# A change to a kernel

A Trainium2 kernel in raw Bass. Each change is traced through the code before it is run; then its result is given, and at the end why.

## The inputs

From the reference program:

~~~python
kernel_name = 'mk_gnn_preln_d4_gnn_r16_f1f02d'
~~~

The reference program's inputs, by name, type and shape:

~~~text
x: float32 [6250, 128]
src: int32 [100000]
dst: int32 [100000]
edge_attr_128: float32 [100000, 128]
edge_type_2: int32 [100000]
edge_type_200: int32 [100000]
L0_gnn_W1: float32 [128, 128]
L0_gnn_W2: float32 [128, 128]
L0_gnn_W3: float32 [128, 128]
L0_gnn_re_attention_weight: float32 [200]
L0_gnn_u: float32 [384]
L0_gnn_en_weight: float32 [128, 128]
L0_gnn_re_weight: float32 [128, 128]
L0_gnn_re_specific_attention: float32 [128]
L1_gnn_W: float32 [128, 128]
L1_gnn_att_src: float32 [8, 16]
L1_gnn_att_dst: float32 [8, 16]
L1_gnn_bias: float32 [128]
L2_gnn_w_self_W: float32 [128, 128]
L2_gnn_w_self_b: float32 [128]
L2_gnn_w_nei_W: float32 [128, 128]
L2_gnn_w_edge_W: float32 [128, 128]
L3_gnn_W_data: float32 [128, 128]
L3_gnn_b_data: float32 [128]
L3_gnn_W_control: float32 [128, 128]
L3_gnn_b_control: float32 [128]
L3_gnn_W_self: float32 [128, 128]
L3_gnn_b_self: float32 [128]
~~~

## The kernel

This version passes the check below. Parts that the changes do not touch are left out, as marked.

~~~python
from contextlib import ExitStack
import concourse.bass as bass
from concourse import mybir
ALU = mybir.AluOpType
ACT = mybir.ActivationFunctionType
F32 = mybir.dt.float32
BF16 = mybir.dt.bfloat16
I32 = mybir.dt.int32
I16 = mybir.dt.int16
AX_X = mybir.AxisListType.X
RMAX = bass.bass_isa.ReduceOp.max
RADD = bass.bass_isa.ReduceOp.add
N = 6250
D = 128
E = 100000
NREL = 200
EP, EC = 125, 800
NT = 49
NP = NT * 128
NW = 25
WN = 256
NT0 = E // 128 + NW
NTL = (E + NW * 142) // 128
NTB = 7
TG, TJ = 16, 51
BIG = 1.0e30
# ... lines 27 to 29 left out
class Queues:
# ... lines 31 to 37 left out
    def wait(self, eng, *tokens):
        for tok in tokens:
            if tok is None:
                continue
            if isinstance(tok, list):
                self.wait(eng, *tok)
                continue
            sem, value = tok
            key = id(sem)
            if self.seen[eng].get(key, 0) >= value:
                continue
            self.seen[eng][key] = value
            self.items[eng].append(lambda e, s=sem, v=value: e.wait_ge(s, v))
    def op(self, eng, fn, *tokens):
        self.wait(eng, *tokens)
        self.count[eng] += 1
        sem = self.sem[eng]
        self.items[eng].append(lambda e: fn(e).then_inc(sem, 1))
        return (sem, self.count[eng])
    def quiet(self, eng, fn, *tokens):
        self.wait(eng, *tokens)
        self.items[eng].append(fn)
    def dma(self, eng, sem, fn, *tokens):
        self.wait(eng, *tokens)
        self.dcount[id(sem)] = self.dcount.get(id(sem), 0) + 16
        self.items[eng].append(lambda e: fn(e).then_inc(sem, 16))
        return (sem, self.dcount[id(sem)])
    def now(self, eng):
        return (self.sem[eng], self.count[eng])
def program(nc, x, src, dst, edge_attr_128, edge_type_2, edge_type_200,
            W1, W2, W3, relw, u, en_w, re_w, re_att,
            gW, att_src, att_dst, gbias,
            w_self_W, w_self_b, w_nei_W, w_edge_W,
            W_data, b_data, W_control, b_control, W_self, b_self, out, stop_at=99):
    ctx = ExitStack()
    with ctx:
        def sb(name, shape, dt=F32):
            return ctx.enter_context(nc.sbuf_tensor(name, shape, dt))
        def sem(name):
            return ctx.enter_context(nc.semaphore(name))
        def dram(name, shape, dt=F32):
            return nc.dram_tensor(name, shape, dt).ap()
# ... lines 80 to 86 stand in the diff
        IDX0 = sb("IDX0", [128, NTB * 128], I32)
        KEY0 = sb("KEY0", [128, NTB * 128])
        WE0 = sb("WE0", [128, NTB * 128])
        SC1 = sb("SC1", [128, NTB * 128])
        SC2 = sb("SC2", [128, NTB * 128])
        IDX1 = sb("IDX1", [128, NTB * 128], I32)
        KEY1 = sb("KEY1", [128, NTB * 128])
        OH = sb("OH", [128, 4, WN])
        OHB = sb("OHB", [128, 4, WN], BF16)
        OHT = sb("OHT", [128, 4, WN], BF16)
        WTAB0 = sb("WTAB0", [1, NTB * 128], I16)
        WTAB1 = sb("WTAB1", [1, NTB * 128], I16)
        IOTA = sb("IOTA", [128, WN])
        IOTAB = sb("IOTAB", [128, WN], BF16)
        IOI = sb("IOI", [128, WN], I32)
        IDENT = sb("IDENT", [128, 128])
        IDENTB = sb("IDENTB", [128, 128], BF16)
        TRI = sb("TRI", [128, 128])
        ONES = sb("ONES", [128, 128])
        BD = sb("BD", [128, 8])
        WT = sb("WT", [128, 12, 128])
        RHS1 = sb("RHS1", [128, 144])
        ADC = sb("ADC", [128, 16])
        COLS = sb("COLS", [128, 16])
        RELB = sb("RELB", [128, NREL])
        BIAS1 = sb("BIAS1", [128, D])
        ROWS = sb("ROWS", [1, 512])
        AD3 = sb("AD3", [128, 50, 24], BF16)
        ST = sb("ST", [128, 640])
        SI = sb("SI", [128, 64], I32)
        RDEG = sb("RDEG", [128, NT])
        CUM0 = sb("CUM0", [128, NW])
        PS = [ctx.enter_context(nc.psum_tensor(f"PS{i}", [128, 512], F32)) for i in range(8)]
        TAB = [dram(f"TAB{i}", (NP, D)) for i in range(3)]
        TABQ = dram("TABQ", (NP, 132))
# ... lines 122 to 128 stand in the diff
        RECA = dram("RECA", (E, 2), I32)
        RECB = dram("RECB", (E, 2), I32)
        EA = dram("EA", (E, D))
        TW0 = dram("TW0", (NTB, 128), I16)
        TW1 = dram("TW1", (NTB, 128), I16)
        TBT = dram("TBT", (NTB, 128), I32)
        KFD = dram("KFD", (128, NTB * 128))
        I3D = dram("I3D", (128, NTB * 128), I32)
        ATTD = dram("ATTD", (128, NW * WN))
        q = Queues({n: sem(f"e_{n}") for n in ("v", "a", "t", "p", "s")})
        s_in = [sem(f"in{i}") for i in range(40)]
        s_g = [sem(f"g{i}") for i in range(34)]
        s_h = [sem(f"h{i}") for i in range(16)]
        s_m = [sem(f"m{i}") for i in range(24)]
        s_r0, s_r1 = sem("r0"), sem("r1")
        s_fin = sem("fin")
        s_join = sem("join")
        def V(fn, *w):
            return q.op("v", fn, *w)
        def A(fn, *w):
            return q.op("a", fn, *w)
        def T(fn, *w):
            return q.op("t", fn, *w)
        def P(fn, *w):
            return q.op("p", fn, *w)
        def vv():
            return q.now("v")
        def VC(fn, *w):
            return q.op("v", fn, q.now("v"), *w)
# ... lines 158 to 162 left out
        c0 = P(lambda e: e.memset(IDENT[:, :], 0.0))
        c1 = P(lambda e: e.memset(TRI[:, :], 0.0))
        c_ones = P(lambda e: e.memset(ONES[:, :], 1.0))
        c2 = P(lambda e: e.memset(BD[:, :], 1.0))
        c_id = affine(IDENT[:, :], ALU.not_equal, 1.0, [[-1, 128]], 1, 0, c2)
        c_tri = affine(TRI[:, :], ALU.is_ge, 1.0, [[-1, 128]], 1, 0, c2)
        c3 = affine(BD[:, :], ALU.is_ge, 0.0, [[-16, 8]], 1, 0, c2)
        c_bd = affine(BD[:, :], ALU.is_ge, 0.0, [[16, 8]], -1, 15, c3)
        c4 = P(lambda e: e.iota(IOI[:, :], pattern=[[1, WN]], base=0, channel_multiplier=0))
        c_tt = P(lambda e: e.iota(SI[:, 0:NTB], pattern=[[128, NTB]], base=0, channel_multiplier=1))
        c5 = P(lambda e: e.tensor_copy(IOTA[:, :], IOI[:, :]), c4)
        c_io = P(lambda e: e.tensor_copy(IOTAB[:, :], IOI[:, :]), c4)
        c_idb = P(lambda e: e.tensor_copy(IDENTB[:, :], IDENT[:, :]), c_id)
# ... lines 176 to 202 left out
        l_gb = load(26, BIAS1[:, :], gbias.rearrange("(a n) -> a n", a=1).to_broadcast([128, D]), eng="a")
# ... lines 204 to 219 left out
        def cst(eng, *toks):
            q.wait(eng, *toks)
        def place(key, nb, padded, msk, scn, pos, posi, w0, tot_out, work, base_out=None):
# ... lines 223 to 280 left out
        t_v1 = VC(lambda e: e.tensor_tensor(v1, v1, wi, ALU.bitwise_or))
# ... lines 282 to 291 left out
        def general():
# ... lines 293 to 341 left out
            q.wait("s", prev[0], prev[1], w1)
            ends = {n: q.now(n) for n in q.names if q.count[n]}
            for n in q.names:
                for m, tok in ends.items():
                    q.wait(n, tok)
# ... lines 347 to 354 left out
        for n in ("v", "t", "p", "s"):
            q.wait(n, t_flag, t_pos0, d_v1 if n == "s" else None)
# ... lines 357 to 438 left out
        q.wait("s", d3)
# ... lines 440 to 451 left out
        KR = [HN[:, 0:49, :].rearrange("p a b -> p (a b)")[:, k * 896:(k + 1) * 896].rearrange("p (b l) -> p b l", l=128) for k in range(5)]
# ... lines 453 to 492 left out
        d_kf = q.dma("s", s_in[31], lambda e: e.dma_start(KFD, WE0[:, :]), e1)
        e1 = columns(IDX1, KR[1], t_dec, (2, 3), e1)
        t_i3 = columns(IDX0, KR[2], t_dec, (0, 1), e1)
# ... lines 496 to 498 left out
        def window(e, n, tab, t):
            key = n
            if key not in wregs:
                wregs[key] = [e.alloc_register(f"w_{n}_{i}") for i in range(8)]
            if t % 8 == 0:
                e.load(wregs[key], tab[0:1, t:t + 8])
            return e.snap(wregs[key][t % 8], min_val=0, max_val=NW - 1)
        GD = GR[:, 0:32 * 128].rearrange("p (a d) -> p a d", d=128)
        def run_gather(acc, tab, table, idx, key, wgt, ready, extra=None, n=NTL):
# ... lines 508 to 515 left out
        def sum_pass(acc, tab, fetch, key, wgt, ready, extra, mm, n=NTL):
# ... lines 517 to 535 left out
                        def go(e):
                            w = window(e, "v", tab, t)
                            sl = acc[:, bass.ds(w * WN, WN)]
                            return e.tensor_tensor(sl, sl, PS[t % 4][:, 0:WN], ALU.add)
# ... lines 540 to 548 left out
        def attr_sp(e):
# ... lines 550 to 552 left out
            for which in (0, 1):
                with (e.If_eq(r, 0) if which == 0 else e.Else()):
                    table = edge_attr_128 if which == 0 else EA
                    for t in range(NTL):
# ... lines 557 to 562 left out
                        e.dma_start(GD[:, s, :], table[bass.ds(v, 128), :]).then_inc(s_h[s], 16)
        q.wait("s", t_i3)
# ... lines 565 to 606 left out
            def go(k0, k1, toks):
                for a in range(k0, k1, 4):
                    b = min(a + 4, k1)
                    bank = PS[6 + (a // 4) % 2]
                    for k in range(a, b):
                        mt = T(lambda e, k=k, a=a, bank=bank: e.transpose(
                            bank[:, (k - a) * 128:(k - a + 1) * 128], HN[:, k, 0:128], IDENT[:, :]),
                            toks[k], ev.get(a // 4 - 2))
                    ev[a // 4] = A(lambda e, a=a, b=b, bank=bank: e.activation(
                        dst_t[:, a * 128:b * 128], bank[:, 0:(b - a) * 128], ACT.Relu), mt, *w)
                    for k in range(a, b):
                        outs[k] = ev[a // 4]
# ... lines 619 to 625 left out
        ACC = RA[:, 0:NW * WN]
        z0 = V(lambda e: e.memset(RA[:, NP:NW * WN], 0.0), t_c1)
        tr, ht = transposer(ACC, t_c1, t_v1, d_v1)
        HF = HN[:, :, 0:128]
        tab_tok = []
# ... lines 631 to 635 left out
        ht = list(ht.values())
# ... lines 637 to 664 left out
        t_ = V(lambda e: e.tensor_copy(U3B, COLS[:, 2:3].to_broadcast([128, 128])), l_u, t_e0)
# ... lines 666 to 713 left out
        RET = ST[:, 500:628]
# ... lines 715 to 733 left out
        NG = -(-NT0 // GS)
        S0, QE = SC1, SC2
        MG, FG, ZG = ST[:, 0:80], ST[:, 80:160], ST[:, 160:240]
        GM, SW = ST[:, 240:320], ST[:, 320:352]
        MR = ST[0:1, 352:356]
# ... lines 739 to 743 left out
        pe_t, gat, ohb, oh0, mm0, ad0, lasts0, exp_t, fac_t = {}, {}, {}, {}, {}, {}, {}, {}, {}
# ... lines 745 to 751 left out
            def go(e):
                w = window(e, "v", WTAB0, t)
                return e.scalar_tensor_tensor(out=junk[:, t % 2, :], in0=IOTA[:, :], scalar=KEY0[:, t:t + 1],
                                              in1=PB[:, bass.ds(w * WN, WN)], op0=ALU.is_equal, op1=ALU.mult,
                                              accum_out=S0[:, t:t + 1])
# ... lines 757 to 772 left out
        def stage4(g):
            sl = group_of(g)
            V(lambda e: e.tensor_tensor(QE[:, sl], QE[:, sl], WE0[:, sl], ALU.add), vv(), t_z0)
        def stage5(g):
            sl = group_of(g)
            t_ = V(lambda e: e.tensor_reduce(GM[:, g:g + 1], QE[:, sl], AX_X, ALU.max), vv())
            st_m[g] = T(lambda e: e.matmul(PS[4 + g % 2][0:1, 0:128], GM[:, g:g + 1], IDENT[:, :],
                                           start=True, stop=True), t_, st_b.get(g - 2))
        def stage6(g):
            t_ = V(lambda e: e.tensor_reduce(MR[:, g % 4:g % 4 + 1], PS[4 + g % 2][0:1, 0:128], AX_X, ALU.max),
# ... lines 783 to 785 left out
        def stage7(g):
            sl = group_of(g)
            if g == 0:
                t_ = V(lambda e: e.tensor_copy(MG[:, 0:1], PS[6][:, 0:1]), st_m[0], vv())
            else:
                t_ = V(lambda e: e.tensor_tensor(MG[:, g:g + 1], MG[:, g - 1:g], PS[6 + g % 2][:, 0:1], ALU.max),
# ... lines 792 to 795 left out
        def stage8(g):
            sl = group_of(g)
            t_ = V(lambda e: e.tensor_scalar(QE[:, sl], QE[:, sl], MG[:, g:g + 1], None, ALU.subtract), vv())
# ... lines 799 to 808 left out
        def add0(t):
            g = t // GS
            first = t % GS == 0
            def go(e):
                w = window(e, "v2", WTAB0, t)
                sl = ACC[:, bass.ds(w * WN, WN)]
                if first:
                    return e.scalar_tensor_tensor(out=sl, in0=sl, scalar=FG[:, g:g + 1], in1=PS[t % 4][:, 0:WN],
                                                  op0=ALU.mult, op1=ALU.add)
                return e.tensor_tensor(sl, sl, PS[t % 4][:, 0:WN], ALU.add)
# ... lines 819 to 823 left out
        for t in range(NT0 + GS + LAG + 4):
# ... lines 825 to 827 left out
            for k, fn in enumerate(stages):
                g, r = divmod(t - GS - at[k], GS)
                if r == 0 and 0 <= g < NG:
                    fn(g)
# ... lines 832 to 835 left out
        d_l0 = ad0[NT0 - 1]
        MX = MG[:, NG - 1:NG]
        VC(lambda e: e.tensor_scalar(GM[:, 0:NG], MG[:, 0:NG], MX, None, ALU.subtract), q.now("a"))
        t_ = A(lambda e: e.activation(GM[:, 0:NG], GM[:, 0:NG], ACT.Exp), vv())
        VC(lambda e: e.tensor_tensor(ZG[:, 0:NG], ZG[:, 0:NG], GM[:, 0:NG], ALU.mult), t_)
        VC(lambda e: e.tensor_reduce(COLS[:, 12:13], ZG[:, 0:NG], AX_X, ALU.add))
        t_z = P(lambda e: e.partition_all_reduce(COLS[:, 13:14], COLS[:, 12:13], 128, RADD), vv())
        VC(lambda e: e.tensor_scalar(RC[:, 0:NG], IOTA[:, 0:NG], float(GS), None, ALU.mult))
        for w in range(NW):
            VC(lambda e, w=w: e.tensor_scalar(RC[:, 128:128 + NG], RC[:, 0:NG], CUM0[:, w:w + 1], None, ALU.is_lt))
            VC(lambda e, w=w: e.tensor_tensor(RC[:, 256:256 + NG], RC[:, 128:128 + NG], GM[:, 0:NG], ALU.mult))
# ... lines 847 to 878 stand in the diff
        t_ = VC(lambda e: e.tensor_copy(RET, PS[0][:, 0:128]), m)
        m = T(lambda e: e.matmul(PS[1][:, 0:16], RET, ADC[:, :], start=True, stop=True), t_, t_adc)
        V(lambda e: e.tensor_copy(RHS1[:, 128:144], PS[1][:, 0:16]), m)
        t_rhs = V(lambda e: e.tensor_copy(RHS1[:, 0:128], WT[:, iGW, :]))
        evt, mtt = {}, {}
        def pre1_t(k0, k1):
            for k in range(k0, k1):
                g = k // 4
                mtt[k] = T(lambda e, k=k, g=g: e.transpose(
                    PS[4 + g % 2][:, (k % 4) * 128:(k % 4 + 1) * 128], ACC[:, k * 128:(k + 1) * 128], IDENT[:, :]),
                    d_l0, evt.get(g - 2))
# ... lines 890 to 897 left out
        tr, ht = transposer(ACC)
        ev, evk = {}, {}
        cnt_g = [0]
        tab_tok = []
        def post1(k0, k1, toks):
            tr(k0, k1, toks)
            for a in range(k0, k1, 3):
# ... lines 905 to 912 left out
                ev[g] = A(lambda e, a=a, b=b, bank=bank: e.activation(
                    HN[:, a:b, :], bank[:, 0:(b - a) * 144].rearrange("p (a b) -> p a b", b=144), ACT.Copy), mt_)
            tab_tok.append(store_rows(TABG, HN[:, :, 0:136], s_m[11], k0, k1, ev[g]))
        norm_pipe(pre1, post1, pre_t=pre1_t)
        t_hw = ev[max(ev)]
        d_g = tab_tok[-1]
        t_x1 = evt[12]
        AR = ST[:, 0:NT * 8].rearrange("p (t h) -> p t h", h=8)
        AF = RC[:, 0:NT * 8].rearrange("p (t h) -> p t h", h=8)
        V(lambda e: e.memset(AD3[:, :, :], 0.0), t_rhs)
        VC(lambda e: e.tensor_copy(AR, HN[:, :, 136:144]), t_hw)
        for k in range(3):
            part = AD3[:, 0:NT, 8 * k:8 * k + 8]
            VC(lambda e, part=part: e.tensor_copy(part, AR))
            if k < 2:
# ... lines 928 to 1172 stand in the diff
        VC(lambda e: e.tensor_tensor(SN[2], SN[0], SN[1], ALU.max))
        VC(lambda e: e.tensor_tensor(SN[0], SN[0], SN[2], ALU.subtract))
        VC(lambda e: e.tensor_tensor(SN[1], SN[1], SN[2], ALU.subtract))
        A(lambda e: e.activation(SN[3], SN[0], ACT.Exp), vv())
        t_ = A(lambda e: e.activation(SN[4], SN[1], ACT.Exp))
        VC(lambda e: e.tensor_tensor(n8[5], DEN, n8[3], ALU.mult), t_)
        VC(lambda e: e.tensor_tensor(SN[5], SN[5], SN[4], ALU.add))
        VC(lambda e: e.reciprocal(SN[6], SN[5]))
        VC(lambda e: e.tensor_tensor(SN[3], SN[3], SN[6], ALU.mult))
        VC(lambda e: e.tensor_tensor(SN[4], SN[4], SN[6], ALU.mult))
        def h16(v):
            return v.unsqueeze(2).to_broadcast([128, NT * 8, 16])
        S4 = SUMS.rearrange("p t (h c) -> p t h c", c=16)
        H4 = HN[:, :, 0:128].rearrange("p t (h c) -> p t h c", c=16)
        t_n = vv()
# ... lines 1188 to 1201 left out
        HT = RA[:, 0:NP]
        tr, ht = transposer(HT, t_wtr)
        tab_tok = []
# ... lines 1205 to 1208 left out
        ht = list(ht.values())
        d_t2 = tab_tok[-1]
        AG = RB[:, 0:NW * WN]
# ... lines 1212 to 1218 left out
        def own_term(t):
# ... lines 1220 to 1222 left out
            sl = slice(k * 128, (k + 1) * 128)
# ... lines 1224 to 1253 left out
        tr, ht = transposer(HT)
        cst("t", l_b2, l_b3, l_b4)
        ev = {}
# ... lines 1257 to 1286 left out
        q.wait("v", z7, ev2[12])
# ... lines 1288 to 1303 left out
        q.wait("s", outs[-1])
# ... lines 1305 to 1331 left out
def kernel(**inputs):
# ... lines 1333 to 1338 left out
    for name in _INS:
        a = _np.ascontiguousarray(inputs[name])
        arrays[f"in_{name}_dram"] = a
        args.append(nc.dram_tensor(f"in_{name}_dram", a.shape, _mybir.dt.from_np(a.dtype), kind="ExternalInput").ap())
    for i, (shape, dtype) in enumerate(_OUTS):
        dt = _mybir.dt.from_np(_np.dtype(dtype))
        args.append(nc.dram_tensor(f"out_{i}_dram", shape, dt, kind="ExternalOutput").ap())
# ... lines 1346 to 1348 left out
~~~

## The check

Each version is built for the chip and then run in the instruction-level simulator with its race detector on. The run must end, and the outputs must be finite and agree with the reference within bounds. A version can fail by a data race, a semaphore race, a deadlock, NaN or inf, wrong values, a read of memory that it has not written, or a refusal by the build. The simulator fills memory that was never written with NaN and refuses most reads of bytes that still belong to an earlier tile. The race detector takes semaphore waits and drains, with what follows from them, as order. Queue order serves between TensorE's matmuls and transposes, except in the row-tile case below; on another engine it does not order a compute instruction's write after an earlier compute instruction's read, whatever the distance. It also counts as data races, when nothing orders them, two engines on one PSUM bank and 32-partition quadrant, reads included; two matmuls from different row tiles of one tiling mode into one bank and quadrant; and two Pool instructions in which different Q7 cores both read or both write the same 16 partitions, the cores being counted from each operand's start partition. A wait on an engine's compute instruction covers its earlier compute instructions. Most reads of SBUF or PSUM bytes last written under another tensor's name are refused, padding included.

## Change 1, to the kernel above

~~~diff
--- before.py
+++ after.py
@@ -80,7 +80,7 @@
         XS = sb("XS", [128, NT, D])
         HN = sb("HN", [128, NT, 144])
         RA = sb("RA", [128, 6528])
-        RB = sb("RB", [128, NW * 290])
+        RB = sb("RB", [128, NW * 292])
         RC = sb("RC", [128, 6528])
         RING = sb("RING", [128, 34, 145])
         GR = RING[:, :, :].rearrange("p a b -> p (a b)")
@@ -122,7 +122,6 @@
         TABG = dram("TABG", (NP, 136))
         TAB2 = dram("TABN", (NP, D))
         TAB3 = dram("TABM", (2 * NP, D))
-        SPB = dram("SPB", (128, NTL, 136))
         REC0 = dram("REC0", (NTB * 128 * 128, 1), I32)
         REC1 = dram("REC1", (E + 128, 1), I32)
         RECX = dram("RECX", (E // 16 + 1, 128), I32)
@@ -847,32 +846,6 @@
             VC(lambda e, w=w: e.tensor_reduce(SW[:, w:w + 1], RC[:, 256:256 + NG], AX_X, ALU.max))
         VC(lambda e: e.reciprocal(COLS[:, 14:15], COLS[:, 13:14]), t_z)
         t_sw = VC(lambda e: e.tensor_scalar(SW[:, 0:NW], SW[:, 0:NW], COLS[:, 14:15], None, ALU.mult))
-        def two_phase_a(table, wd, idx, gs, nring, spill, ready, per_tile, per_group, s_sp):
-            RG = GR[:, 0:nring * wd].rearrange("p (a d) -> p a d", d=wd)
-            free = {}
-            t0 = 0
-            groups = []
-            while t0 < NTL:
-                t1 = min(t0 + gs, (t0 // TJ + 1) * TJ if gs == 17 else NTL, NTL)
-                groups.append((t0, t1))
-                t0 = t1
-            ngr = nring // gs
-            toks = {}
-            lasts = []
-            for gi, (a, b) in enumerate(groups):
-                base = (gi % ngr) * gs
-                for t in range(a, b):
-                    s = base + t - a
-                    toks[t] = q.dma("p", s_g[s], lambda e, s=s, t=t: e.indirect_dma_start(
-                        RG[:, s, :], None, table, bass.IndirectOffsetOnAxis(ap=idx[:, t:t + 1], axis=0)),
-                        ready, free.get(gi - ngr))
-                    per_tile(t)
-                gt = [toks[t] for t in range(a, b)]
-                d = q.dma("s", s_sp[gi % ngr], lambda e, a=a, b=b, base=base: e.dma_start(
-                    spill[:, a:b, :], RG[:, base:base + b - a, :]), gt)
-                free[gi] = [d, per_group(gi, a, b, RG[:, base:base + b - a, :], gt)]
-                lasts.append(d)
-            return lasts[-ngr:]
         V(lambda e: e.tensor_scalar(ADC[:, 0:8], BD[:, :], COLS[:, 4:5], None, ALU.mult), l_as, c_bd, c_idb)
         t_adc = V(lambda e: e.tensor_scalar(ADC[:, 8:16], BD[:, :], COLS[:, 5:6], None, ALU.mult), l_ad)
         m = T(lambda e: e.transpose(PS[0][:, 0:128], WT[:, iGW, :], IDENT[:, :]), l_w[iGW], d_l0)
@@ -928,245 +901,235 @@
                 VC(lambda e, part=part: e.tensor_copy(AF, part))
                 VC(lambda e: e.tensor_tensor(AR, AR, AF, ALU.subtract))
         t_ad3 = vv()
-        EE = RA[:, :].rearrange("p (j g h) -> p j g h", g=TG, h=8)
-        AE = RB[:, 0:6528].rearrange("p (j g h) -> p j g h", g=TG, h=8)
-        z2 = VC(lambda e: e.memset(RA[:, :], 0.0), [ev[k] for k in ev])
-        z3 = VC(lambda e: e.memset(RB[:, 0:6528], 0.0))
-        ohb, tr, oht, lk, evd = {}, {}, {}, {}, {}
-        pend = []
-        def lk_tile(t):
-            gi = t // 17
-            j0 = t % TJ
-            ohb[t] = V(lambda e: e.tensor_scalar(OHB[:, t % 4, :], IOTAB[:, :], KEY1[:, t:t + 1], None, ALU.is_equal),
-                       tr.get(t - 4), z3)
-            pb = PS[4 + t % 4][:, 0:128].bitcast(BF16)
+        NL1 = 816
+        NC1 = NL1 // 16
+        OBR = RA[:, :].bitcast(BF16).rearrange("p (a b) -> p a b", b=WN)
+        AC1 = RB[:, :].rearrange("p (n f) -> p n f", f=146)
+        GRP = [GR[:, 0:2336], GR[:, 2336:4672], RC[:, 4192:6528]]
+        GRP = [g.rearrange("p (a f) -> p a f", f=146) for g in GRP]
+        ECH = [RC[:, 0:128], RC[:, 128:256]]
+        K8, KT = RC[:, 256:384], RC[:, 384:512]
+        BN = RC[:, 512:640]
+        FW, FV, RV, RW = (RC[:, 640 + 128 * k:768 + 128 * k] for k in range(4))
+        AEC, DCH = RC[:, 1152:1280], RC[:, 1280:1408]
+        NER, NBR, NBB, KLR = RC[0:1, 1408:2224], RC[0:1, 2224:3040], RC[0:1, 3040:3856], WE0[0:1, 0:816]
+        TR17, V17 = ST[0:1, 0:136], ST[0:1, 136:272]
+        F17 = [ST[0:1, 272:408], ST[0:1, 408:544]]
+        CFR = RC[0:1, 3856:3984]
+        TRB, VBR = OH[0:1, 3, 0:128], OH[0:1, 3, 128:256]
+        FBR, CBR = WE0[0:1, 0:128], WE0[0:1, 128:256]
+        OHR, OHN = WE0[0:1, 256:512], WE0[0:1, 512:768]
+        R18, DR = ST[0:1, 544:562], ST[0:1, 562:570]
+        F18 = ST[:, 576:612].rearrange("p (a k) -> p a k", k=18)
+        all_hw = [ev[k] for k in ev]
+        V(lambda e: e.memset(RB[:, :], 0.0), all_hw, t_x1, tab_tok)
+        z4 = vv()
+        V(lambda e: e.memset(BN, 0.0), all_hw)
+        for g in GRP:
+            V(lambda e, g=g: e.memset(g[:, :, 144:146], 1.0), d_l0)
+        V(lambda e: e.memset(TR17, -BIG))
+        V(lambda e: e.memset(F17[1], -BIG))
+        V(lambda e: e.memset(CBR, -BIG), d_l0)
+        V(lambda e: e.memset(R18[:, 8:18], 0.0))
+        VC(lambda e: e.memset(R18[:, 16:17], 1.0))
+        V(lambda e: e.tensor_scalar(SC1[:, 0:NL1], KEY1[:, 0:NL1], 255.5, -BIG, ALU.is_gt, ALU.mult), t_i3)
+        V(lambda e: e.tensor_scalar(SC2[:, 0:NL1], KEY1[:, 0:NL1], -0.5, -BIG, ALU.is_lt, ALU.mult))
+        VC(lambda e: e.tensor_tensor(SC1[:, 0:NL1], SC1[:, 0:NL1], SC2[:, 0:NL1], ALU.add))
+        l_kf = q.dma("s", s_in[33], lambda e: e.dma_start(SC2[:, :], KFD), d_kf, vv())
+        for a, b in ((0, 512), (512, NL1)):
+            m = T(lambda e, a=a, b=b: e.matmul(PS[4 + a // 512][0:1, 0:b - a], IDENT[:, 127:128], SC2[:, a:b],
+                                               start=True, stop=True), l_kf, all_hw, evt[12], [ht[k] for k in ht])
+        V(lambda e: e.tensor_copy(KLR[:, 0:512], PS[4][0:1, 0:512]), m)
+        VC(lambda e: e.tensor_copy(KLR[:, 512:NL1], PS[5][0:1, 0:NL1 - 512]))
+        KFR = SC2[0:1, 0:NL1]
+        VC(lambda e: e.memset(NER[:, 0:1], 1.0), l_kf, all_hw)
+        VC(lambda e: e.tensor_tensor(NER[:, 1:NL1], KFR[:, 1:NL1], KLR[:, 0:NL1 - 1], ALU.not_equal))
+        VC(lambda e: e.tensor_scalar(NER, NER, -BIG, None, ALU.mult))
+        VC(lambda e: e.tensor_tensor(KLR, KFR, KLR, ALU.not_equal))
+        VC(lambda e: e.tensor_scalar(KLR, KLR, -BIG, None, ALU.mult))
+        VC(lambda e: e.tensor_tensor(NBR, NER, KLR, ALU.add))
+        VC(lambda e: e.memset(NBB, -BIG))
+        VC(lambda e: e.tensor_tensor(NBB[:, 0:NL1 - 1], NER[:, 1:NL1], KLR[:, 0:NL1 - 1], ALU.add))
+        VC(lambda e: e.memset(NBB.rearrange("p (c g) -> p c g", g=16)[:, :, 15:16], -BIG))
+        t_pre = VC(lambda e: e.memset(CBR, -BIG))
+        ohb1, tr1, oht1, lk1, gt1, mmb, adb, adh, ohx, gx = {}, {}, {}, {}, {}, {}, {}, {}, {}, {}
+        red, e_t, f_t, ex_t, fac, scw = {}, {}, {}, {}, {}, {}
+        small, big_v, big_a, dr_t = {}, {}, {}, {}
+        wlast, wb = {}, {}
+        def rows_of(t):
+            return GRP[(t // 16) % 3][:, t % 16, :]
+        def gather1(t):
+            gt1[t] = q.dma("p", s_g[t % 34], lambda e: e.indirect_dma_start(
+                rows_of(t)[:, 0:136], None, TABG, bass.IndirectOffsetOnAxis(ap=IDX1[:, t:t + 1], axis=0)),
+                [d_g, t_i3, d_l0, z4], all_hw, mmb.get(t - 48), gt1.get(t - 34))
+        def onehot1(t):
+            ohb1[t] = V(lambda e: e.tensor_scalar(OBR[:, t % 51, :], IOTAB[:, :], KEY1[:, t:t + 1], None, ALU.is_equal),
+                        tr1.get(t - 51), ohx.get(t - 51), all_hw)
+            pb = PS[3 + t % 2][:, 0:128].bitcast(BF16)
             for h in range(2):
-                tr[t] = T(lambda e, h=h: e.transpose(pb[:, h * 128:h * 128 + 128],
-                                                     OHB[:, t % 4, h * 128:(h + 1) * 128], IDENTB[:, :]),
-                          ohb[t], oht.get(t - 4), c_idb)
-            oht[t] = A(lambda e: e.activation(OHT[:, t % 4, :], pb, ACT.Copy),
-                       tr[t], lk.get(t - 4))
-            pend.append(t)
-            if len(pend) > 2 or t == NTL - 1:
-                while len(pend) > (0 if t == NTL - 1 else 2):
-                    look(pend.pop(0))
+                tr1[t] = T(lambda e, h=h: e.transpose(pb[:, h * 128:h * 128 + 128],
+                                                      OBR[:, t % 51, h * 128:(h + 1) * 128], IDENTB[:, :]),
+                           ohb1[t], oht1.get(t - 2), c_idb, t_pre)
+            oht1[t] = A(lambda e: e.activation(OHT[:, t % 4, :], pb, ACT.Copy), tr1[t], lk1.get(t - 4))
         def look(t):
-            gi = grp_of[t]
-            c = (t - grp_start[t]) * 24
-            bank = PS[gi % 3]
+            c = (t % 16) * 24
             def go(e, h):
-                w = window(e, "t", WTAB1, t) if h == 0 else wlast["v"]
-                wlast["v"] = w
-                return e.matmul(bank[:, c:c + 24], OHT[:, t % 4, h * 128:(h + 1) * 128],
+                if h == 0:
+                    wlast["v"] = window(e, "t", WTAB1, t)
+                w = wlast["v"]
+                return e.matmul(PS[5][:, c:c + 24], OHT[:, t % 4, h * 128:(h + 1) * 128],
                                 AD3[:, bass.ds(w * 2 + h, 1), :].rearrange("p a b -> p (a b)"),
                                 start=(h == 0), stop=(h == 1))
-            T(lambda e: go(e, 0), oht[t], t_ad3, evd.get(gi - 3))
-            lk[t] = T(lambda e: go(e, 1))
-            if t == grp_end[t]:
-                a, b = grp_start[t], t + 1
-                tg, j = a // TJ, a % TJ
-                pv = bank[:, 0:24 * (b - a)].rearrange("p (t k h) -> p t h k", k=3, h=8)
-                evd[gi] = V(lambda e: e.tensor_reduce(AE[:, j:j + b - a, tg, :], pv, AX_X, ALU.add), lk[t], z3)
-        wlast = {}
-        grp_of, grp_start, grp_end = {}, {}, {}
-        t0, gi = 0, 0
-        while t0 < NTL:
-            t1 = min(t0 + 17, (t0 // TJ + 1) * TJ, NTL)
-            for t in range(t0, t1):
-                grp_of[t], grp_start[t], grp_end[t] = gi, t0, t1 - 1
-            t0, gi = t1, gi + 1
-        def as_group(gi, a, b, rows, gt):
-            tg, j = a // TJ, a % TJ
-            return A(lambda e: e.activation(EE[:, j:j + b - a, tg, :], rows[:, :, 128:136], ACT.Copy), gt, z2)
-        cst("v", t_x1)
-        sp1 = two_phase_a(TABG, 136, IDX1, 17, 34, SPB, [d_g, t_i3, d_l0], lk_tile, as_group, [s_m[20], s_m[21]])
-        VC(lambda e: e.tensor_tensor(RA[:, :], RA[:, :], RB[:, 0:6528], ALU.add), q.now("a"))
-        VC(lambda e: e.scalar_tensor_tensor(out=RA[:, :], in0=RA[:, :], scalar=0.2, in1=RA[:, :],
-                                            op0=ALU.mult, op1=ALU.max))
-        IN = SC1[:, 0:TG * TJ]
-        VC(lambda e: e.memset(SC1[:, NTL:TG * TJ], -BIG))
-        VC(lambda e: e.tensor_scalar(IN[:, 0:NTL], KEY1[:, 0:NTL], 255.5, -BIG, ALU.is_gt, ALU.mult))
-        VC(lambda e: e.tensor_scalar(SC2[:, 0:NTL], KEY1[:, 0:NTL], -0.5, -BIG, ALU.is_lt, ALU.mult))
-        VC(lambda e: e.tensor_tensor(IN[:, 0:NTL], IN[:, 0:NTL], SC2[:, 0:NTL], ALU.add))
-        for g in range(TG):
-            V(lambda e, g=g: e.tensor_tensor(EE[:, :, g, :], EE[:, :, g, :],
-                                             IN[:, g * TJ:(g + 1) * TJ].unsqueeze(2).to_broadcast([128, TJ, 8]),
-                                             ALU.add), *( [vv()] if g == 0 else []))
-        t_e = vv()
-        RK8 = RC[:, :].rearrange("p (j g h) -> p j g h", g=TG, h=8)
-        l_kf = q.dma("s", s_in[33], lambda e: e.dma_start(SC2[:, :], KFD), d_kf, vv())
-        VC(lambda e: e.memset(SC2[:, NTL:TG * TJ], 8191.0), l_kf)
-        s_ = vv()
-        for g in range(TG):
-            V(lambda e, g=g: e.tensor_copy(RK8[:, :, g, :],
-                                           SC2[:, g * TJ:(g + 1) * TJ].unsqueeze(2).to_broadcast([128, TJ, 8])), s_)
-        t_k8 = vv()
-        ROWE = RB[:, 0:6528]
-        def blocks(dst_t, src_t, tok, act, out_tok=None):
-            evb, mb = {}, {}
-            for g in range(13):
-                j0, j1 = 4 * g, min(4 * g + 4, TJ)
-                bank = PS[g % 4]
-                for j in range(j0, j1):
-                    mb[g] = T(lambda e, j=j, j0=j0, bank=bank: e.transpose(
-                        bank[:, (j - j0) * 128:(j - j0 + 1) * 128], src_t[:, j * 128:(j + 1) * 128], IDENT[:, :]),
-                        tok, evb.get(g - 4))
-                evb[g] = act(g, j0, j1, bank, mb[g], mb)
-            return evb[12]
-        def copy_to(dst_t):
-            def f(g, j0, j1, bank, mtok, _):
-                return A(lambda e: e.activation(dst_t[:, j0 * 128:j1 * 128], bank[:, 0:(j1 - j0) * 128], ACT.Copy),
-                         mtok)
-            return f
-        t_re = blocks(ROWE, RA, t_e, copy_to(ROWE))
-        t_rk = blocks(RC, RC, [t_k8, t_re], copy_to(RC))
-        VC(lambda e: e.tensor_copy(COLS[:, 0:1], RC[:, 0:1]), t_rk)
-        VC(lambda e: e.tensor_copy(COLS[:, 1:2], RC[:, 6527:6528]))
-        BN = HX = None
-        BND = GR[:, 0:3264].bitcast(BF16)
-        VC(lambda e: e.tensor_tensor(BND[:, 1:6528], RC[:, 1:6528], RC[:, 0:6527], ALU.not_equal), sp1)
-        VC(lambda e: e.memset(BND[:, 0:1], 0.0))
-        VC(lambda e: e.tensor_scalar(BND, BND, -BIG, None, ALU.mult))
-        VC(lambda e: e.tensor_reduce(COLS[:, 2:3], BND, AX_X, ALU.min))
-        VC(lambda e: e.tensor_tensor_scan(ROWE, BND, ROWE, -BIG, ALU.add, ALU.max), t_re)
-        VC(lambda e: e.tensor_copy(COLS[:, 3:4], ROWE[:, 6527:6528]))
-        L1R = ST[0:1, 0:512]
-        def row_of(k, col, tok):
-            return T(lambda e: e.matmul(PS[4][0:1, 128 * k:128 * k + 128], COLS[:, col:col + 1], IDENT[:, :],
-                                        start=True, stop=True), tok)
-        for k, col in enumerate((0, 1, 2, 3)):
-            m = row_of(k, col, vv())
-        VC(lambda e: e.tensor_copy(L1R.rearrange("p (k h g) -> p k g h", h=8, g=TG),
-                                   PS[4][0:1, :].rearrange("p (k g h) -> p k g h", g=TG, h=8)), m)
-        KF, KL, BR, FR = (L1R[:, 128 * k:128 * k + 128].rearrange("p (h g) -> p h g", g=TG) for k in range(4))
-        XR = ST[0:1, 512:640]
-        NE = XR.rearrange("p (h g) -> p h g", g=TG)
-        CR = RC[0:1, 0:128]
-        C3 = CR.rearrange("p (h g) -> p h g", g=TG)
-        TR2 = RC[0:1, 128:256]
-        T3 = TR2.rearrange("p (h g) -> p h g", g=TG)
-        FC = RC[0:1, 256:384]
-        FC3 = FC.rearrange("p (h g) -> p h g", g=TG)
-        CO = RC[0:1, 384:512]
-        VC(lambda e: e.memset(XR, -BIG))
-        VC(lambda e: e.tensor_tensor(NE[:, :, 1:TG], KF[:, :, 1:TG], KL[:, :, 0:TG - 1], ALU.not_equal))
-        VC(lambda e: e.tensor_scalar(NE[:, :, 1:TG], NE[:, :, 1:TG], -BIG, None, ALU.mult))
-        def carry(forward, vals3):
-            VC(lambda e: e.memset(TR2, -BIG))
-            if forward:
-                VC(lambda e: e.tensor_tensor(T3[:, :, 1:TG], NE[:, :, 1:TG], BR[:, :, 1:TG], ALU.add))
-                VC(lambda e: e.tensor_tensor_scan(FC, TR2, vals3, -BIG, ALU.add, ALU.max))
-                VC(lambda e: e.memset(CR, -BIG))
-                VC(lambda e: e.tensor_tensor(C3[:, :, 1:TG], FC3[:, :, 0:TG - 1], NE[:, :, 1:TG], ALU.add))
-            else:
-                VC(lambda e: e.tensor_tensor(T3[:, :, 0:TG - 1], NE[:, :, 1:TG], BR[:, :, 0:TG - 1], ALU.add))
-                VC(lambda e: e.tensor_tensor_scan(FC[:, ::-1], TR2[:, ::-1], vals3[:, ::-1], -BIG, ALU.add, ALU.max))
-                VC(lambda e: e.memset(CR, -BIG))
-                VC(lambda e: e.tensor_tensor(C3[:, :, 0:TG - 1], FC3[:, :, 1:TG], NE[:, :, 1:TG], ALU.add))
-            VC(lambda e: e.tensor_copy(CO.rearrange("p (g h) -> p h g", h=8), C3))
-            m_ = T(lambda e: e.matmul(PS[5][:, 0:1], CO, ONES[0:1, 0:1], start=True, stop=True), vv())
-            return VC(lambda e: e.tensor_copy(COLS[:, 4:5], PS[5][:, 0:1]), m_)
-        carry(True, L1R[:, 384:512])
-        VC(lambda e: e.tensor_tensor_scan(ROWE, BND, ROWE, COLS[:, 4:5], ALU.add, ALU.max))
-        B2 = BND
-        VC(lambda e: e.tensor_tensor_scan(RC[:, 6527:0:-1] if False else RC[:, 512:513], BND[:, 0:1], ROWE[:, 6527:6528],
-                                          -BIG, ALU.add, ALU.max))
-        def back(init):
-            VC(lambda e: e.tensor_tensor(ROWE[:, 6527:6528], ROWE[:, 6527:6528], init, ALU.max)
-               if init is not None else e.tensor_copy(COLS[:, 5:6], ROWE[:, 6527:6528]))
-            VC(lambda e: e.tensor_copy(COLS[:, 5:6], ROWE[:, 6527:6528]))
-            VC(lambda e: e.tensor_tensor_scan(ROWE[:, 0:6527][:, ::-1], BND[:, 1:6528][:, ::-1],
-                                              ROWE[:, 0:6527][:, ::-1], COLS[:, 5:6], ALU.add, ALU.max))
-        back(None)
-        m = T(lambda e: e.matmul(PS[4][0:1, 0:128], ROWE[:, 0:1], IDENT[:, :], start=True, stop=True), vv())
-        VC(lambda e: e.tensor_copy(FR, PS[4][0:1, 0:128].rearrange("p (g h) -> p h g", h=8)), m)
-        carry(False, L1R[:, 384:512])
-        back(COLS[:, 4:5])
-        t_rows = vv()
-        def fin(g, j0, j1, bank, mtok, _):
-            ct = A(lambda e: e.activation(RC[:, j0 * 128:j1 * 128], bank[:, 0:(j1 - j0) * 128], ACT.Copy), mtok, t_rows)
-            vt = V(lambda e: e.tensor_tensor(RA[:, j0 * 128:j1 * 128], RA[:, j0 * 128:j1 * 128],
-                                             RC[:, j0 * 128:j1 * 128], ALU.subtract), ct, t_re)
-            tail.append((j0, j1, vt))
-            return ct
-        tail = []
-        blocks(None, ROWE, t_rows, fin)
-        for j0, j1, vt in tail:
-            t_m = A(lambda e, j0=j0, j1=j1: e.activation(RA[:, j0 * 128:j1 * 128], RA[:, j0 * 128:j1 * 128], ACT.Exp),
-                    vt)
-        MM_ = RC[:, :].rearrange("p (j g h) -> p j g h", g=TG, h=8)
-        t_xb = P(lambda e: e.tensor_tensor(XS[:, :, :], XS[:, :, :], BIAS1[:, :].unsqueeze(1).to_broadcast([128, NT, 128]),
-                                           ALU.add), l_gb, vv())
-        AC1 = RB[:, :].rearrange("p (n f) -> p n f", f=145)
-        z4 = VC(lambda e: e.memset(RB[:, :], 0.0), t_m)
-        mmb, adb, ohx, gx = {}, {}, {}, {}
-        prep = {}
-        RG = RING[:, :, :]
-        grps, g_at = [], {}
-        t0 = 0
-        while t0 < NTL:
-            gi = len(grps)
-            t1 = min(t0 + 9 - gi % 2, NTL)
-            grps.append((t0, t1, (0, 9, 17, 26)[gi % 4]))
-            for t in range(t0, t1):
-                g_at[t] = gi
-            t0 = t1
-        s_rp = [s_m[22], s_m[23], s_in[38], s_in[39]]
-        tok_rp = {}
-        rp_ready = [sp1, vv()]
-        def tile_b(t):
-            gi = g_at[t]
-            a0, a1, base = grps[gi]
-            if t == a0:
-                tok_rp[gi] = q.dma("s", s_rp[gi % 4], lambda e: e.dma_start(
-                    RG[:, base:base + a1 - a0, 0:136], SPB[:, a0:a1, :]), rp_ready,
-                    mmb.get(grps[gi - 4][1] - 1) if gi >= 4 else None)
-            rows, tok = RG[:, base + t - a0, :], tok_rp[gi]
-            if t == a0:
-                b = a1
-                for a_, b_ in ((t, b),):
-                    tg, j = a_ // TJ, a_ % TJ
-                    n = b_ - a_
-                    A(lambda e: e.activation(RG[:, base:base + n, 128:136], EE[:, j:j + n, tg, :], ACT.Copy), tok, t_m)
-                    prep[gi] = A(lambda e: e.activation(RG[:, base:base + n, 136:144], MM_[:, j:j + n, tg, :], ACT.Copy), t_m)
-                    ones_t = P(lambda e: e.memset(RG[:, base:base + n, 144:145], 1.0), tok)
-                    prep[gi] = [prep[gi], ones_t]
-            hb = V(lambda e: e.tensor_scalar(OHB[:, t % 4, :], IOTAB[:, :], KEY1[:, t:t + 1], None, ALU.is_equal),
-                   ohx.get(t - 4))
-            ohx[t] = A(lambda e: e.activation(OH[:, t % 4, :], OHB[:, t % 4, :], ACT.Copy), hb, mmb.get(t - 4))
-            gx[t] = P(lambda e: e.tensor_tensor(
+            T(lambda e: go(e, 0), oht1[t], t_ad3, red.get(t // 16 - 1), t_pre)
+            lk1[t] = T(lambda e: go(e, 1))
+        def v8(ap):
+            return ap.rearrange("p (g h) -> p g h", h=8)
+        def c0(c):
+            red[c] = V(lambda e: e.tensor_reduce(v8(AEC), PS[5][:, 0:384].rearrange("p (t k h) -> p t h k", k=3, h=8),
+                                                 AX_X, ALU.add), lk1[16 * c + 15])
+            V(lambda e: e.tensor_copy(v8(K8), SC2[:, 16 * c:16 * c + 16].unsqueeze(2).to_broadcast([128, 16, 8])),
+              big_v.get(c - 1), l_kf)
+        def c1(c):
+            E_ = ECH[c % 2]
+            V(lambda e: e.tensor_tensor(v8(E_), v8(AEC), GRP[c % 3][:, :, 128:136], ALU.add), red[c],
+              [gt1[t] for t in range(16 * c, 16 * c + 16)])
+            VC(lambda e: e.scalar_tensor_tensor(out=E_, in0=E_, scalar=0.2, in1=E_, op0=ALU.mult, op1=ALU.max))
+            e_t[c] = VC(lambda e: e.tensor_tensor(
+                v8(E_), v8(E_), SC1[:, 16 * c:16 * c + 16].unsqueeze(2).to_broadcast([128, 16, 8]), ALU.add))
+            T(lambda e: e.transpose(PS[6][:, 0:128], E_, IDENT[:, :]), e_t[c], ex_t.get(c - 1), t_pre)
+            big_v[c] = T(lambda e: e.transpose(PS[6][:, 128:256], K8, IDENT[:, :]))
+            big_a[c] = A(lambda e: e.activation(KT, PS[6][:, 128:256], ACT.Copy), big_v[c], f_t.get(c - 1))
+        def c2(c):
+            V(lambda e: e.tensor_tensor(BN[:, 1:128], KT[:, 1:128], KT[:, 0:127], ALU.not_equal), big_a[c])
+            f_t[c] = VC(lambda e: e.tensor_scalar(BN[:, 1:128], BN[:, 1:128], -BIG, None, ALU.mult))
+            t_ = VC(lambda e: e.tensor_tensor_scan(FW, BN, PS[6][:, 0:128], -BIG, ALU.add, ALU.max))
+            small[c] = T(lambda e: e.matmul(PS[7][0:1, 0:128], FW[:, 127:128], IDENT[:, :], start=True, stop=True),
+                         t_, fac.get(c - 1))
+            V(lambda e: e.tensor_copy(
+                TR17.rearrange("p (h g) -> p h g", g=17)[:, :, 1:17],
+                NBR[:, 16 * c:16 * c + 16].unsqueeze(1).to_broadcast([1, 8, 16])))
+            V(lambda e: e.tensor_copy(V17.rearrange("p (h g) -> p h g", g=17)[:, :, 0:1],
+                                      F17[(c - 1) % 2].rearrange("p (h g) -> p h g", g=17)[:, :, 16:17]))
+        def c3(c):
+            V(lambda e: e.tensor_copy(V17.rearrange("p (h g) -> p g h", g=17)[:, 1:17, :],
+                                      PS[7][0:1, 0:128].rearrange("p (g h) -> p g h", h=8)), small[c], vv())
+            VC(lambda e: e.tensor_tensor_scan(F17[c % 2], TR17, V17, -BIG, ALU.add, ALU.max), dr_t.get(c - 1))
+            t_ = VC(lambda e: e.tensor_tensor(
+                v8(CFR), F17[c % 2].rearrange("p (h g) -> p g h", g=17)[:, 0:16, :],
+                NER[:, 16 * c:16 * c + 16].unsqueeze(2).to_broadcast([1, 16, 8]), ALU.add))
+            small[c] = T(lambda e: e.matmul(PS[7][:, 128:129], CFR, ONES[0:1, 0:1], start=True, stop=True), t_)
+        def c4(c):
+            V(lambda e: e.tensor_copy(COLS[:, 0:1], PS[7][:, 128:129]), small[c])
+            VC(lambda e: e.tensor_tensor_scan(FV, BN, FW, COLS[:, 0:1], ALU.add, ALU.max))
+            VC(lambda e: e.tensor_copy(COLS[:, 1:2], FV[:, 127:128]))
+            t_ = VC(lambda e: e.tensor_tensor_scan(RV[:, 0:127][:, ::-1], BN[:, 1:128][:, ::-1], FV[:, 0:127][:, ::-1],
+                                                   COLS[:, 1:2], ALU.add, ALU.max))
+            small[c] = T(lambda e: e.matmul(PS[7][0:1, 256:384], RV[:, 0:1], IDENT[:, :], start=True, stop=True), t_)
+            V(lambda e: e.tensor_copy(
+                TRB.rearrange("p (h g) -> p h g", g=16),
+                NBB[:, 16 * c:16 * c + 16].unsqueeze(1).to_broadcast([1, 8, 16])))
+        def c5(c):
+            V(lambda e: e.tensor_copy(VBR.rearrange("p (h g) -> p g h", g=16),
+                                      PS[7][0:1, 256:384].rearrange("p (g h) -> p g h", h=8)), small[c])
+            VC(lambda e: e.tensor_tensor_scan(FBR[:, ::-1], TRB[:, ::-1], VBR[:, ::-1], -BIG, ALU.add, ALU.max))
+            t_ = VC(lambda e: e.tensor_tensor(
+                v8(CBR)[:, 0:15, :], FBR.rearrange("p (h g) -> p g h", g=16)[:, 1:16, :],
+                NER[:, 16 * c + 1:16 * c + 16].unsqueeze(2).to_broadcast([1, 15, 8]), ALU.add))
+            small[c] = T(lambda e: e.matmul(PS[7][:, 384:385], CBR, ONES[0:1, 0:1], start=True, stop=True), t_)
+            key = KEY1[0:1, 16 * c:16 * c + 1]
+            V(lambda e: e.tensor_scalar(OHR, IOTA[0:1, :], key, None, ALU.is_equal))
+            scw[c] = V(lambda e: e.tensor_scalar(OHN, IOTA[0:1, :], key, None, ALU.not_equal))
+        def c6(c):
+            V(lambda e: e.tensor_tensor(RW[:, 127:128], FV[:, 127:128], PS[7][:, 384:385], ALU.max), small[c])
+            VC(lambda e: e.tensor_copy(COLS[:, 2:3], RW[:, 127:128]))
+            t_ = VC(lambda e: e.tensor_tensor_scan(RW[:, 0:127][:, ::-1], BN[:, 1:128][:, ::-1], FV[:, 0:127][:, ::-1],
+                                                   COLS[:, 2:3], ALU.add, ALU.max))
+            big_v[c] = T(lambda e: e.transpose(PS[6][:, 256:384], RW, IDENT[:, :]), t_)
+            small[c] = T(lambda e: e.matmul(PS[7][0:1, 392:400], RW[:, 0:1], IDENT[:, 0:8], start=True, stop=True))
+        def c7(c):
+            G_ = GRP[c % 3]
+            t_ = V(lambda e: e.tensor_tensor(DCH, ECH[c % 2], PS[6][:, 256:384], ALU.subtract), small[c],
+                   ex_t.get(c - 1))
+            A(lambda e: e.activation(G_[:, :, 136:144], v8(PS[6][:, 256:384]), ACT.Copy), t_)
+            ex_t[c] = A(lambda e: e.activation(G_[:, :, 128:136], v8(DCH), ACT.Exp))
+            V(lambda e: e.tensor_tensor(DR, F17[(c - 1) % 2].rearrange("p (h g) -> p g h", g=17)[:, 16, :],
+                                        PS[7][0:1, 392:400], ALU.subtract))
+            dr_t[c] = VC(lambda e: e.tensor_scalar(DR, DR, 0.0, None, ALU.min))
+            ta = A(lambda e: e.activation(R18[:, 0:8], DR, ACT.Exp), dr_t[c])
+            for h in range(2):
+                T(lambda e, h=h: e.matmul(PS[7][:, 416 + 18 * h:434 + 18 * h], OHN[:, 128 * h:128 * h + 128],
+                                          ONES[0:1, 0:18], start=True, stop=False), ta, scw[c], dr_t[c])
+                small[c] = T(lambda e, h=h: e.matmul(PS[7][:, 416 + 18 * h:434 + 18 * h], OHR[:, 128 * h:128 * h + 128],
+                                                     R18, start=False, stop=True))
+        def c8(c):
+            fac[c] = V(lambda e: e.tensor_copy(ST[:, 576:612], PS[7][:, 416:452]), small[c])
+        def rescale(c):
+            t = 16 * c
+            def go(e):
+                wb["s"] = window(e, "v", WTAB1, t)
+                a = RB[:, bass.ds(wb["s"] * 292, 292)].rearrange("p (b f) -> p b f", f=146)[:, :, 0:128]
+                a = a.rearrange("p b (h k) -> p b h k", k=16)
+                return e.tensor_tensor(a, a, F18[:, :, 0:8].unsqueeze(3).to_broadcast([128, 2, 8, 16]), ALU.mult)
+            def go2(e):
+                a = RB[:, bass.ds(wb["s"] * 292, 292)].rearrange("p (b f) -> p b f", f=146)[:, :, 128:146]
+                return e.tensor_tensor(a, a, F18, ALU.mult)
+            V(go, fac[c], adb.get(t - 1), z4)
+            scw[c] = V(go2)
+        def apply1(t):
+            rows = rows_of(t)
+            c = t // 16
+            ohx[t] = A(lambda e: e.activation(OH[:, t % 3, :], OBR[:, t % 51, :], ACT.Copy), ohb1[t], mmb.get(t - 3))
+            gx[t] = V(lambda e: e.tensor_tensor(
                 rows[:, 0:128].rearrange("p (h c) -> p h c", c=16), rows[:, 0:128].rearrange("p (h c) -> p h c", c=16),
-                EE[:, t % TJ, t // TJ, :].unsqueeze(2).to_broadcast([128, 8, 16]), ALU.mult), tok, t_m)
+                rows[:, 128:136].unsqueeze(2).to_broadcast([128, 8, 16]), ALU.mult), gt1[t], ex_t[c])
             for h in range(2):
-                mmb[t] = T(lambda e, h=h: e.matmul(PS[t % 4][:, h * 145:(h + 1) * 145], OH[:, t % 4, h * 128:(h + 1) * 128],
-                                                   rows, start=True, stop=True), gx[t], ohx[t], prep[gi], adb.get(t - 4))
+                mmb[t] = T(lambda e, h=h: e.matmul(PS[t % 3][:, h * 146:(h + 1) * 146], OH[:, t % 3, h * 128:(h + 1) * 128],
+                                                   rows, start=True, stop=True), gx[t], ohx[t], adb.get(t - 3), t_pre)
         def add_b(t):
+            if t % 16 == 0:
+                rescale(t // 16)
             for h in range(2):
                 def go(e, h=h):
                     if h == 0:
                         wb["v"] = window(e, "v", WTAB1, t)
-                    sl = RB[:, bass.ds(wb["v"] * 290 + 145 * h, 145)]
-                    return e.tensor_tensor(sl, sl, PS[t % 4][:, 145 * h:145 * h + 145], ALU.add)
-                adh[t, h] = V(go, mmb[t], adh.get((t - 1, h)), z4)
+                    sl = RB[:, bass.ds(wb["v"] * 292 + 146 * h, 146)]
+                    return e.tensor_tensor(sl, sl, PS[t % 3][:, 146 * h:146 * h + 146], ALU.add)
+                adh[t, h] = V(go, mmb[t], adh.get((t - 1, h)), scw[t // 16] if t % 16 == 0 else None)
             adb[t] = adh[t, 1]
-        wb, adh = {}, {}
-        for t in range(NTL + 3):
-            if t < NTL:
-                tile_b(t)
-            if t >= 3:
-                add_b(t - 3)
+        steps = [(c0, 3), (c1, 4), (c2, 5), (c3, 6), (c4, 7), (c5, 8), (c6, 9), (c7, 10), (c8, 12)]
+        LAG1 = 28
+        for t in range(NL1 + LAG1 + 3):
+            if t < NL1:
+                gather1(t)
+                onehot1(t)
+            if 0 <= t - 2 < NL1:
+                look(t - 2)
+            for fn, at_ in steps:
+                c, r = divmod(t - 15 - at_, 16)
+                if r == 0 and 0 <= c < NC1:
+                    fn(c)
+            if 0 <= t - LAG1 - 2 < NL1:
+                add_b(t - LAG1 - 2)
+            if 0 <= t - LAG1 < NL1:
+                apply1(t - LAG1)
+        t_m = adb[NL1 - 1]
+        t_xb = P(lambda e: e.tensor_tensor(XS[:, :, :], XS[:, :, :], BIAS1[:, :].unsqueeze(1).to_broadcast([128, NT, 128]),
+                                           ALU.add), l_gb, t_m)
         SN = [SC1[:, 0:392], SC1[:, 400:792], SC2[:, 0:392], SC2[:, 400:792], RC[:, 1024:1416], WE0[:, 0:392], WE0[:, 400:792]]
         n8 = [s.rearrange("p (t h) -> p t h", h=8) for s in SN]
         CT = WE0[:, 800:849]
         HA = WE0[:, 849:896]
         SUMS, DEN, SM, DEG = AC1[:, 0:NT, 0:128], AC1[:, 0:NT, 128:136], AC1[:, 0:NT, 136:144], AC1[:, 0:NT, 144]
+        CT2 = RC[:, 1416:1416 + NT]
         VC(lambda e: e.tensor_scalar(CT, DEG, 1.0, None, ALU.max), q.now("a"))
         VC(lambda e: e.reciprocal(RDEG[:, :], CT))
         VC(lambda e: e.tensor_scalar(CT, DEG, 1.0, None, ALU.min))
         VC(lambda e: e.tensor_scalar(CT, CT, -1.0, BIG, ALU.add, ALU.mult))
         def b8(v):
             return v.unsqueeze(2).to_broadcast([128, NT, 8])
-        VC(lambda e: e.tensor_tensor(n8[0], SM, b8(RDEG[:, :]), ALU.mult))
+        VC(lambda e: e.tensor_scalar(CT2, AC1[:, 0:NT, 145], 1.0, None, ALU.max))
+        VC(lambda e: e.reciprocal(CT2, CT2))
+        VC(lambda e: e.tensor_tensor(n8[0], SM, b8(CT2), ALU.mult))
         VC(lambda e: e.tensor_tensor(n8[0], n8[0], b8(CT), ALU.add))
         VC(lambda e: e.tensor_tensor(n8[1], HN[:, :, 128:136], HN[:, :, 136:144], ALU.add))
         VC(lambda e: e.scalar_tensor_tensor(out=SN[1], in0=SN[1], scalar=0.2, in1=SN[1], op0=ALU.mult, op1=ALU.max))
~~~

### Trace

1. The hunks in order.
   - RB grows from `NW * 290` to `NW * 292` floats per partition.
   - The DRAM tensor `SPB` goes.
   - `two_phase_a` goes, with its spill DMAs on `s_sp`.
   - The middle of layer 1 is replaced by a chunked pipeline over 816 tiles. It uses RA as bf16 `OBR` (51 slots), RB as `AC1`, and three row groups in RING and RC. Scratch lies in RC, ST, WE0 and OH. PSUM banks 0-2 hold the sums, 3-4 the one-hot transposes, 5 the lookup, 6 the chunk transposes and 7 the small rows. The gathers use semaphores `s_g`.
   - The tail adds `CT2` and reads column 145.

2. Space and views. RB is 25·292·4 = 29200 bytes, 200 more than before. The printed buffers sum as follows:
   - XS 25088, HN 28224, RA 26112, RB 29200, RC 26112 and RING 19720 give 154456.
   - Seven [128, 896] 4-byte tensors add 25088, giving 179544.
   - OH, OHB and OHT add 8192, and the two WTABs add 3584, giving 191320.
   - IOTA through CUM0 add 20104, giving 211424.

   The Trainium skill's SBUF page puts the usable space at about 208 KiB, or 212992 bytes, so about 1.5 KiB is left. `OBR` is 13056 bf16 = 51·256. `AC1` is 7300 = 50·146. A group is 16·146 = 2336, RING holds 4930 ≥ 4672, and RC 4192+2336 = 6528. All views fit.

3. Tile count. NTL = 103550 // 128 = 808, and NL1 = 816 = 51·16. The tables are 896 wide, so `window` at t = 808 reads inside WTAB1. What the padding columns of KEY1 hold is set in lines left out. The mask on `KEY1 > 255.5` or `< -0.5` is computed for all 816 columns.

4. Gathers. Does `gather1(t)` overwrite rows still in use? Tile t shares its row with t-48, and `mmb.get(t - 48)` is set by `apply1`, which ran 20 iterations earlier (LAG1 = 28). For t = 48, `apply1(0)` ran at iteration 28. `gt1.get(t - 34)` keeps one DMA per semaphore in flight. The ones in columns 144:146 are disjoint from 0:136, and the matmul's `t_pre` covers those memsets. This closes on `mmb.get(t - 48), gt1.get(t - 34)`.

5. One-hots. Slot t % 51 is rewritten after `tr1.get(t - 51)` and `ohx.get(t - 51)`. `ohx[t-51]` was issued at iteration t-23, so both tokens exist. Banks 3 and 4 alternate. The transpose of t waits `oht1.get(t - 2)`, issued two iterations before. Bank 4's earlier use for `KLR` is closed by `t_pre`.

6. Lookup in bank 5. The writer is `look`: `T(lambda e: go(e, 0), oht1[t], t_ad3, red.get(t // 16 - 1), t_pre)`, into columns (t % 16)·24 of `PS[5]`. The reader is `c0`: `red[c] = V(... tensor_reduce(... PS[5][:, 0:384] ...), lk1[16 * c + 15])`. There is only one bank, so tile 16(c+1) must not write until `red[c]` is done. Is `red[c]` set when that tile's wait is built?

7. The loop by hand.
   - The body order is `gather1(t)`, `onehot1(t)`, `look(t - 2)`, then the steps.
   - At iteration 17, `look(15)` sets `lk1[15]`. For `c0`, divmod(17-18, 16) gives c = -1, so nothing runs.
   - At iteration 18, `look(16)` runs first. It evaluates `red.get(16 // 16 - 1)` = `red.get(0)`.
   - `c0(0)` runs at t - 15 - 3 = 0, which is t = 18. That is the same iteration, but after `look`.
   - `red` is therefore still empty, `.get` returns None, and `q.wait` skips it by `if tok is None: continue`.
   - At iteration 19, `look(17)` finds `red[0]`, one tile late.
   - In the middle, c = 25: `look(416)` and `c0(25)` both fall at iteration 418, again `look` first.
   - The last such pair is `look(800)` with `c0(49)`, both at iteration 802.

8. Does another edge order the two?
   - The two matmuls of tile 16 wait on `oht1[16]`, an ACT copy that follows `tr1[16]` and `ohb1[16]`.
   - TensorE's newest Vector token by then is `ohb1[18]`, from the transposes of tile 18 in the same iteration. All of these Vector instructions precede `red[0]`, so TensorE has no wait on `red[0]` before writing `PS[5][:, 0:24]`.
   - In the other direction, `red[0]` waits only for `lk1[15]`. The Vector instructions before it in the queue wait on `tr1.get(t - 51)`, `ohx.get(t - 51)` and older work, none of which reaches `lk1[16]`.

   Neither precedes the other, and both touch bank 5 on all quadrants. The PSUM page of the Trainium skill states that a TensorE write and a VectorE read in one bank and quadrant at once are a collision, and that the hardware does not arbitrate. The data overlaps too: tile 16 writes columns 0:24, which `red[0]` reads for tile 0. This is a fault.

9. Bank 6. `c1` transposes into 0:128 after `ex_t.get(c - 1)`. ACT copies columns 128:256 to KT, and Vector reads the bank in `c2` only after `big_a[c]`. In `c7` ACT waits for the Vector subtraction. Closed.

10. Bank 7. `c2` waits `fac.get(c - 1)`, issued at `c8(c-1)` = iteration 16c+11, before `c2(c)` at 16c+20. The factor matmuls wait on `dr_t[c]`, which follows the Vector read of 392:400. Closed.

11. Banks 0-2. `apply1(t)` writes `PS[t % 3]` after `adb.get(t - 3)`. In iteration i, `add_b(i-30)` precedes `apply1(i-28)`, so t = i-28 needs `adb[i-31]`, set an iteration earlier. Closed.

12. AEC. `red[c]` rewrites AEC after `c1(c-1)` read it on the same engine. The VC instructions of `c1(c-1)` wait for that read, so it closes. Vector operands from PSUM are one per instruction throughout, and GpSimd touches no PSUM. No operand refusal shows.

13. Forecast. Step 8's fault is built into the issue order and recurs at every chunk boundary from tile 16 on. No simulator timing supplies the missing edge, so a detector working from semaphore order should report bank 5 at the first chunk. Wrong attention terms would be possible as well, but they come after the race. No space or build fault was found ahead of it. The expected failure is a data race between the tile 16 lookup matmul and the chunk 0 reduction.

Verdict before the run: it fails with a data race (chance of passing: 4 in 100).

### Result

The version failed with a semaphore race.

~~~text
SemaphoreRace: DVE (I-161037) waits for semaphore $206 m11 >= 128, which can be met by SP (I-13490) (incremented it to 128) and also by SP (I-13502) (incremented it to 224): on hardware the wait may pass after either.
~~~

## Trying a fix

DVE waits for m11, which is `s_m[11]`, at 128. SP's I-13490 brings it to 128, SP's I-13502 to 224. The `TABG` stores share that semaphore, and `tab_tok` keeps one token per `store_rows` call. The added `memset(RB...)` passes the whole list, so DVE waits at intermediate totals. Later stores are ordered neither after that wait nor after the increments it counts. One wait at `d_g`, the final total, is needed; Pool already uses it. Two further faults need mending. Step 8's bank 5 race needs `c0` before `look(16)`: offset 2 puts it at iteration 17, after `look(15)`. The `TR17` memset overwrites the start of `AR` without a wait on the last `tensor_copy(part, AR)`; making the RB memset a `VC` orders that write after the read.

~~~diff
--- before.py
+++ after.py
@@ -923,5 +923,5 @@
         F18 = ST[:, 576:612].rearrange("p (a k) -> p a k", k=18)
         all_hw = [ev[k] for k in ev]
-        V(lambda e: e.memset(RB[:, :], 0.0), all_hw, t_x1, tab_tok)
+        VC(lambda e: e.memset(RB[:, :], 0.0), all_hw, t_x1, d_g)
         z4 = vv()
         V(lambda e: e.memset(BN, 0.0), all_hw)
@@ -1097,5 +1097,5 @@
                 adh[t, h] = V(go, mmb[t], adh.get((t - 1, h)), scw[t // 16] if t % 16 == 0 else None)
             adb[t] = adh[t, 1]
-        steps = [(c0, 3), (c1, 4), (c2, 5), (c3, 6), (c4, 7), (c5, 8), (c6, 9), (c7, 10), (c8, 12)]
+        steps = [(c0, 2), (c1, 4), (c2, 5), (c3, 6), (c4, 7), (c5, 8), (c6, 9), (c7, 10), (c8, 12)]
         LAG1 = 28
         for t in range(NL1 + LAG1 + 3):
~~~

No store follows `d_g` on m11 in this phase, so its wait has one meaning. `red[c]` now exists before `look(16 * (c + 1))`, while `lk1[16 * c + 15]` and the previous chunk's last `big_v` are already set. Every new wait points to earlier issued work, so no deadlock appears, and space is unchanged. The remaining risk is the padding of `KEY1`, `IDX1` and `WTAB1` in tiles 808 to 815, or an ordering fault hidden in left-out lines. Chance of passing: 77 in 100.

The patched version passed the check.

The run confirms that the patched version passes; it was not run on a chip. The offset change closes bank 5: the lookup of the next chunk's first tile now also waits for the reduction. How `store_rows` and `norm_pipe` order the stores stands in left-out lines; that a later store could meet the wait at 128 rests on the message. "One wait at `d_g`, the final total, is needed" is false: the stores read HN, the memset writes RB, and Pool's gathers hold their own `d_g`. So Vector is ordered more than needed. No hunk was tested alone.

## Why change 1 failed

The Trainium skill's DMA page says that a wait below the full total may pass on a later transfer's increments. Before the change only `d_g = tab_tok[-1]` was waited on, by the gathers.

Its PSUM page forbids a TensorE write beside a Vector read of one bank and quadrant; `evd.get(gi - 3)` over three banks kept them apart. A Vector write over bytes that an earlier Vector instruction read also needs a wait or an explicit drain; there `z2` and `z3` were `VC`.

On a chip this wait alone would do no harm: the list also waits on its last token, and RB does not depend on the stores.

The trace in hindsight. No step visited `all_hw, t_x1, tab_tok`. Of the semaphores the new code uses, step 1 named only the gathers' `s_g`, and it missed that the hunk adds Vector waits on `s_m[11]`. Step 4 went through `gather1` without naming its `d_g`, and did not ask how that token differs from the whole list. The `isinstance(tok, list)` recursion in `wait` and the append in `post1` were there to read.

No step asked either what orders the `TR17` memset after the last read of `AR`, both of which lie at the start of ST.

Steps 6 to 8 hold on the code. That bank 5 fault stood in the failing version but was not the one reported. The patched version lacks it: with offset 2, `c0(0)` runs at iteration 17, so `red[0]` exists when tile 16 waits.

Step 13 ranked that race first without checking the waits the program meets before the pipeline. The space sum in step 2 recounts correctly.

To carry over. When a change passes a list of DMA tokens to a wait, check whether they share one semaphore with transfers still in flight. An intermediate count can be met by a later transfer, unless that transfer is ordered after the wait or after the increments that the wait counts. The full total of all the transfers issued on the semaphore cannot be met before each of them has landed.
